# A change to a kernel

A Trainium2 kernel in Tile for eight cores. Each change is traced through the code before it is run; then its result is given, and at the end why.

## The inputs

From the reference program:

~~~python
kernel_name = 'mk_sandwich_d1_jaxref_r4_3895c6'
_drawn_inputs = setup_float32
def setup_float32(seed: int=0):
    np.random.seed(seed)
    _w = jnp.asarray
    def _L0_attn_setup():
        import jax, jax.numpy as jnp
        import numpy as np
        import math
        B, S, D = (4, 512, 256)
        H = 16
        HD = D // H
        DL = 64
        LAMBDA_DECAY = 0.01
        key = jax.random.key(0)
        ks = jax.random.split(key, 8)
        sc = lambda fan_in: 1.0 / math.sqrt(fan_in)
        return {'x': jax.random.normal(ks[0], (B, S, D), dtype=jnp.float32), 'W_q': jax.random.normal(ks[1], (D, D), dtype=jnp.float32) * sc(D), 'W_k': jax.random.normal(ks[2], (D, D), dtype=jnp.float32) * sc(D), 'W_v': jax.random.normal(ks[3], (D, D), dtype=jnp.float32) * sc(D), 'W_o': jax.random.normal(ks[4], (D, D), dtype=jnp.float32) * sc(D), 'W_down_kv': jax.random.normal(ks[5], (D, DL), dtype=jnp.float32) * sc(D), 'W_up_k': jax.random.normal(ks[6], (DL, D), dtype=jnp.float32) * sc(DL), 'W_up_v': jax.random.normal(ks[7], (DL, D), dtype=jnp.float32) * sc(DL)}
    _L0_attn_in = _L0_attn_setup()
    def _L0_ffn_setup():
        import jax, jax.numpy as jnp
        import numpy as np
        HIDDEN = 256
        N_ROUTED = 16
        N_SHARED = 2
        TOP_K = 2
        MID_R = HIDDEN // 4
        MID_S = HIDDEN // 2
        key = jax.random.key(0)
        ks = jax.random.split(key, 8)
        s = 0.02
        return {'x': jax.random.normal(ks[0], (2, 256, HIDDEN), dtype=jnp.float32), 'router_w': jax.random.normal(ks[1], (HIDDEN, N_ROUTED), dtype=jnp.float32) * s, 'wg_r': jax.random.normal(ks[2], (N_ROUTED, HIDDEN, MID_R), dtype=jnp.float32) * s, 'wu_r': jax.random.normal(ks[3], (N_ROUTED, HIDDEN, MID_R), dtype=jnp.float32) * s, 'wd_r': jax.random.normal(ks[4], (N_ROUTED, MID_R, HIDDEN), dtype=jnp.float32) * s, 'wg_s': jax.random.normal(ks[5], (N_SHARED, HIDDEN, MID_S), dtype=jnp.float32) * s, 'wu_s': jax.random.normal(ks[6], (N_SHARED, HIDDEN, MID_S), dtype=jnp.float32) * s, 'wd_s': jax.random.normal(ks[7], (N_SHARED, MID_S, HIDDEN), dtype=jnp.float32) * s}
    _L0_ffn_in = _L0_ffn_setup()
    _d = {'L0_attn_x': _L0_attn_in['x'], 'L0_attn_W_q': _L0_attn_in['W_q'], 'L0_attn_W_k': _L0_attn_in['W_k'], 'L0_attn_W_v': _L0_attn_in['W_v'], 'L0_attn_W_o': _L0_attn_in['W_o'], 'L0_attn_W_down_kv': _L0_attn_in['W_down_kv'], 'L0_attn_W_up_k': _L0_attn_in['W_up_k'], 'L0_attn_W_up_v': _L0_attn_in['W_up_v'], 'L0_ffn_router_w': _L0_ffn_in['router_w'], 'L0_ffn_wg_r': _L0_ffn_in['wg_r'], 'L0_ffn_wu_r': _L0_ffn_in['wu_r'], 'L0_ffn_wd_r': _L0_ffn_in['wd_r'], 'L0_ffn_wg_s': _L0_ffn_in['wg_s'], 'L0_ffn_wu_s': _L0_ffn_in['wu_s'], 'L0_ffn_wd_s': _L0_ffn_in['wd_s']}
    _x0 = _d['L0_attn_x']
    _d['L0_attn_x'] = jax.random.normal(jax.random.fold_in(jax.random.key(0), 1), (2, 2048, 256), dtype=_x0.dtype)
    del _x0
    return _d
def setup_float32(seed=0):
    import zlib
    import numpy as np
    out = dict(_drawn_inputs(seed))
    spreads = {}
    factors = {}
    for name, (base, spread) in spreads.items():
        noise = np.random.default_rng([zlib.crc32(name.encode()), seed]).standard_normal(out[name].shape)
        drawn = base * np.exp(spread * noise) if base else spread * noise
        out[name] = jnp.asarray(drawn.astype(out[name].dtype))
    for name, factor in factors.items():
        out[name] = (out[name] * factor).astype(out[name].dtype)
    return out
def setup_inputs():
    return {k: jnp.asarray(v).astype(jnp.bfloat16) for k, v in setup_float32(0).items()}
~~~

## The kernel

This version passes the check below.

~~~python
import math
from contextlib import ExitStack
import ml_dtypes
import numpy as np
import concourse.bass as bass
from concourse import mybir
F32 = mybir.dt.float32
BF = mybir.dt.bfloat16
U32 = mybir.dt.uint32
ALU = mybir.AluOpType
ACTF = mybir.ActivationFunctionType
AX = mybir.AxisListType
LAM = 0.01
EPS = 1e-5
def input_shard_spec():
    return {"L0_attn_x": ("core_a", None, None)}
def _tables():
    t = np.zeros((4, 128, 12), np.float32)
    lq = math.log(1.0 / 16.0)
    for c in range(4):
        for p in range(128):
            before = p % 32 < 16
            row = [-LAM, lq] if before else [LAM, -LAM * 511 + lq]
            row += [LAM, -LAM * 511] if before else [-LAM, 0.0]
            row += [math.exp(LAM * 511) if before else 0.0, 0.0 if before else math.exp(LAM * 511)]
            for r in (1, 2, 3):
                if c + r < 4:
                    row.append(0.0 if before else math.exp(-LAM * (512 * r - 511)))
                else:
                    row.append(math.exp(-LAM * (512 * (4 - r) - 511)) if before else 0.0)
            t[c, p, : len(row)] = row
    return t
def kernel(tc, ins, outs):
    nc = tc.nc
    np_bf = ml_dtypes.bfloat16
    x = ins["L0_attn_x"]
    out = outs[0]
    tab_d = nc.inline_tensor(_tables(), name="facs")
    ident_d = nc.inline_tensor(np.eye(128).astype(np_bf), name="ident_bf")
    identf_d = nc.inline_tensor(np.eye(128).astype(np.float32), name="ident_f32")
    jj, ii = np.meshgrid(np.arange(128), np.arange(128), indexing="ij")
    dm_d = nc.inline_tensor(np.exp(-2 * LAM * np.maximum(jj - ii, 0)).astype(np.float32), name="dmat")
    sel = np.zeros((16, 8, 128), np.float32)
    for m in range(8):
        sel[2 * m, m, :64] = 1
        sel[2 * m + 1, m, 64:] = 1
    sel_d = nc.inline_tensor(sel.reshape(16, 1024).astype(np_bf), name="selmat")
    with ExitStack() as es:
        wp = es.enter_context(tc.sbuf_pool(name="wp", bufs=1))
        sb = es.enter_context(tc.sbuf_pool(name="sb", bufs=2))
        pp = es.enter_context(tc.sbuf_pool(name="pp", bufs=4))
        work = [0.0]
        def mm(o, lhsT, rhs, **kw):
            k, m = lhsT.shape[0], lhsT.free_size() if hasattr(lhsT, "free_size") else int(np.prod(lhsT.shape[1:]))
            work[0] += int(np.prod(o.shape[1:])) * k / 128 * m / 128
            nc.tensor.matmul(o, lhsT=lhsT, rhs=rhs, **kw)
        def tr(o, i, idt):
            work[0] += int(np.prod(o.shape[1:])) * i.shape[0] / 128
            nc.tensor.transpose(o, i, idt)
        def W(shape, dt, name):
            return wp.tile(shape, dt, name=name)
        xs = [W([128, 4, 256], BF, f"x{r}") for r in range(4)]
        pid = nc.sync.partition_id()
        def load_x(r):
            nc.sync.dma_start(
                out=xs[r][:],
                in_=x[0, bass.ds(((pid + r) % 4) * 512, 512), :].rearrange("(a p) d -> p a d", p=128),
            )
        wk = W([128, 2, 256], BF, "wk")
        wv = W([128, 2, 256], BF, "wv")
        wq = W([128, 2, 256], BF, "wq")
        wd = W([128, 2, 64], BF, "wd")
        wuk = W([64, 256], BF, "wuk")
        wuv = W([64, 256], BF, "wuv")
        ident = W([128, 128], BF, "ident")
        identf = W([128, 128], F32, "identf")
        tab = W([128, 12], F32, "tab")
        dm = W([128, 1, 128], F32, "dm")
        load_x(0)
        nc.scalar.dma_start(out=wk[:], in_=ins["L0_attn_W_k"][:, :].rearrange("(k p) d -> p k d", p=128))
        nc.scalar.dma_start(out=wv[:], in_=ins["L0_attn_W_v"][:, :].rearrange("(k p) d -> p k d", p=128))
        nc.scalar.dma_start(out=ident[:], in_=ident_d[:, :])
        nc.sync.dma_start(
            out=tab[:], in_=tab_d[bass.ds(pid % 4, 1), :, :].rearrange("a p f -> p (a f)")
        )
        nc.scalar.dma_start(out=wd[:], in_=ins["L0_attn_W_down_kv"][:, :].rearrange("(k p) d -> p k d", p=128))
        nc.scalar.dma_start(out=wq[:], in_=ins["L0_attn_W_q"][:, :].rearrange("(k p) d -> p k d", p=128))
        nc.sync.dma_start(out=wuk[:], in_=ins["L0_attn_W_up_k"][:, :])
        nc.sync.dma_start(out=wuv[:], in_=ins["L0_attn_W_up_v"][:, :])
        load_x(1)
        nc.sync.dma_start(out=dm[:, 0, :], in_=dm_d[:, :])
        load_x(2)
        load_x(3)
        wo = W([128, 2, 256], BF, "wo")
        rw = W([128, 2, 16], BF, "rw")
        wg = W([128, 2, 1280], BF, "wg")
        wu = W([128, 2, 1280], BF, "wu")
        wdn = W([128, 10, 256], BF, "wdn")
        selt = W([16, 1024], BF, "selt")
        nc.sync.dma_start(out=identf[:], in_=identf_d[:, :])
        nc.sync.dma_start(out=wo[:], in_=ins["L0_attn_W_o"][:, :].rearrange("(k p) n -> p k n", p=128))
        nc.sync.dma_start(out=rw[:], in_=ins["L0_ffn_router_w"][:, :].rearrange("(k p) e -> p k e", p=128))
        for dst, r_, s_ in ((wg, "L0_ffn_wg_r", "L0_ffn_wg_s"), (wu, "L0_ffn_wu_r", "L0_ffn_wu_s")):
            for k in range(2):
                nc.sync.dma_start(
                    out=dst[:, k, 0:1024].rearrange("p (e m) -> p e m", m=64),
                    in_=ins[r_][:, k * 128 : (k + 1) * 128, :].rearrange("e p m -> p e m"),
                )
                nc.sync.dma_start(
                    out=dst[:, k, 1024:1280].rearrange("p (e m) -> p e m", m=128),
                    in_=ins[s_][:, k * 128 : (k + 1) * 128, :].rearrange("e p m -> p e m"),
                )
        nc.sync.dma_start(
            out=wdn[:, 0:8, :],
            in_=ins["L0_ffn_wd_r"][:, :, :].rearrange("e m d -> (e m) d").rearrange("(t p) d -> p t d", p=128),
        )
        nc.sync.dma_start(out=wdn[:, 8:10, :], in_=ins["L0_ffn_wd_s"][:, :, :].rearrange("n p d -> p n d"))
        nc.sync.dma_start(out=selt[:], in_=sel_d[:, :])
        es.enter_context(
            tc.manual_schedule(
                engines={
                    mybir.EngineType.PE,
                    mybir.EngineType.Activation,
                    mybir.EngineType.DVE,
                    mybir.EngineType.Pool,
                }
            )
        )
        zero = W([128, 128], BF, "zero")
        nc.gpsimd.memset(zero[:], 0.0)
        mhalf = W([128, 4], F32, "mhalf")
        nc.vector.memset(mhalf[:], -0.5)
        warm = W([128, 4], F32, "warm")
        io512 = W([128, 512], F32, "io512")
        nc.gpsimd.iota(io512[:], pattern=[[1, 512]], base=0, channel_multiplier=0, allow_small_or_imprecise_dtypes=True)
        io16 = io512[:, 0:16]
        facq = W([128, 512], F32, "facq")
        fack = W([128, 512], F32, "fack")
        vs = W([128, 16, 16, 32], BF, "vs")
        qs = W([128, 4, 512], BF, "qs")
        kp = W([128, 4, 512], BF, "kp")
        km = W([128, 4, 512], BF, "km")
        ko = W([128, 4, 3, 512], BF, "ko")
        def banks(pool):
            def get(dt=F32):
                return pool.tile([128, 512 if dt == F32 else 1024], dt, name="w", tag="w")[:]
            return get
        def dup(ap):
            p = ap.shape[0]
            n = ap.shape[1] // 16
            return ap.rearrange("p (h d) -> p h d", d=16).unsqueeze(2).to_broadcast([p, n, 2, 16])
        def stats(blocks, name):
            n = len(blocks)
            st = sb.tile([128, n, 6], F32, name=name + "st", tag=f"st{n}", bufs=4)
            mv = sb.tile([128, n, 2], F32, name=name + "mv", tag=f"mv{n}", bufs=8)
            for i in range(n):
                nc.vector.bn_stats(st[:, i, :], blocks[i])
            for i in range(n):
                nc.vector.bn_aggr(mv[:, i, :], st[:, i, :])
            ve = sb.tile([128, n], F32, name=name + "ve", tag=f"ve{n}", bufs=4)
            nc.vector.tensor_scalar(ve[:], mv[:, :, 1], EPS, None, op0=ALU.add)
            rs = sb.tile([128, n], F32, name=name + "rs", tag=f"rs{n}", bufs=8)
            nc.gpsimd.tensor_tensor(rs[:], ve[:], mhalf[:, 0:n], op=ALU.pow)
            return mv, rs
        xns = [W([128, 4, 256], BF, f"xn{r}") for r in range(4)]
        xnT = [W([128, 2, 512], BF, f"xnT{r}") for r in range(4)]
        xst = {}
        def x_stats(r, half):
            xst[r, half] = stats([xs[r][:, 2 * half + i, :] for i in range(2)], "x")
        def x_norm(r, a, eng):
            mv, rs = xst[r, a // 2]
            i = a % 2
            eng.tensor_scalar(
                xns[r][:, a, :], xs[r][:, a, :], mv[:, i, 0:1], rs[:, i : i + 1], op0=ALU.subtract, op1=ALU.mult
            )
        def x_trans(r, half, bk, copy):
            p = bk(BF)
            for k in range(2):
                for i in range(2):
                    a = 2 * half + i
                    tr(
                        p[:, k * 256 + i * 128 : k * 256 + i * 128 + 128], xns[r][:, a, k * 128 : (k + 1) * 128], ident[:]
                    )
            copy(
                xnT[r][:, :, half * 256 : half * 256 + 256],
                p[:, 0:512].rearrange("p (k n) -> p k n", k=2),
            )
        wck = W([128, 2, 512], BF, "wck")
        wcv = W([128, 2, 256], BF, "wcv")
        wqd = W([128, 2, 512], BF, "wqd")
        def proj(p, w, r, g, c0, c1):
            for k in range(2):
                mm(
                    p[:, 0 : c1 - c0],
                    lhsT=w[:, k, g * 128 : (g + 1) * 128],
                    rhs=xnT[r][:, k, c0:c1],
                    start=k == 0,
                    stop=k == 1,
                )
        def k_out(dst, p, c0, c1, col):
            nc.vector.scalar_tensor_tensor(
                dst, p, tab[:, col : col + 1], fack[:, c0:c1], op0=ALU.mult, op1=ALU.mult
            )
        def prep_k0(g, bk):
            p = bk()
            proj(p, wck, 0, g, 0, 512)
            k_out(kp[:, g, 0:256], p[:, 0:256], 0, 256, 4)
            k_out(km[:, g, 128:512], p[:, 128:512], 128, 512, 5)
        def prep_k0_rest(g, bk):
            p = bk()
            proj(p, wck, 0, g, 256, 512)
            k_out(kp[:, g, 256:512], p[:, 0:256], 256, 512, 4)
        def prep_k(r, g, bk):
            p = bk()
            proj(p, wck, r, g, 0, 512)
            k_out(ko[:, g, r - 1, :], p, 0, 512, 5 + r)
        def prep_q(g0, half, bk):
            p = bk()
            c = slice(half * 256, half * 256 + 256)
            for g in range(2):
                proj(p[:, g * 256 : (g + 1) * 256], wqd, 0, g0 + g, c.start, c.stop)
            nc.vector.tensor_tensor(
                qs[:, g0 : g0 + 2, c],
                p.rearrange("p (g n) -> p g n", g=2),
                facq[:, c].unsqueeze(1).to_broadcast([128, 2, 256]),
                op=ALU.mult,
            )
        def prep_v(r, half, bk, copy):
            p = bk()
            for a in range(4):
                for k in range(2):
                    mm(
                        p[:, a * 128 : (a + 1) * 128],
                        lhsT=xnT[r][:, k, a * 128 : (a + 1) * 128],
                        rhs=wcv[:, k, half * 128 : half * 128 + 128],
                        start=k == 0,
                        stop=k == 1,
                    )
            copy(
                vs[:, 4 * r : 4 * r + 4, 8 * half : 8 * half + 8, 0:16],
                p.rearrange("p (a h d) -> p a h d", a=4, d=16),
            )
        units = [
            [(a, g) for g in (0, 1) for a in (0, 1)],
            [(a, g) for g in (2, 3) for a in (0, 1)],
            [(2, g) for g in range(4)],
            [(3, g) for g in range(4)],
        ]
        order = []
        for u, pairs in enumerate(units):
            if u < 2:
                order += [(a, g, r, h) for r in range(4) for a, g in pairs for h in range(4)]
            else:
                order += [(a, g, r, h) for a, g in pairs for r in range(4) for h in range(4)]
        slot = {ag: (u, i) for u, pairs in enumerate(units) for i, ag in enumerate(pairs)}
        tiles = []
        while order:
            n = 3 - len(tiles) % 2
            tiles.append(order[:n])
            order = order[n:]
        accs = {}
        def qk(ps, t, ti):
            n = 3 - ti % 2
            s = ps.tile([128, n, 512], F32, name="s", tag=f"s{n}")
            pt = pp.tile([128, n, 512], BF, name="p", tag=f"p{n}")
            for kk in range(4):
                for i, (a, g, r, h) in enumerate(t):
                    rows = slice(32 * h, 32 * h + 32)
                    cols = slice(kk * 128, kk * 128 + 128)
                    if r == 0:
                        kt = (kp if kk <= a else km)[rows, g, cols]
                    else:
                        kt = ko[rows, g, r - 1, cols]
                    mm(
                        s[:, i, cols], lhsT=kt, rhs=qs[rows, g, a * 128 : (a + 1) * 128], start=True, stop=True
                    )
            own = [i for i, (a, g, r, h) in enumerate(t) if r == 0]
            while own:
                n = sum(1 for i in own if t[i][0] == t[own[0]][0])
                a, i = t[own[0]][0], own[0]
                v = s[:, i : i + n, a * 128 : (a + 1) * 128]
                nc.vector.tensor_tensor(v, v, dm[:].to_broadcast([128, n, 128]), op=ALU.mult)
                own = own[n:]
            nc.scalar.activation(pt[:, 0 : len(t), :], s[:, 0 : len(t), :], ACTF.Exp)
            return pt
        ready = {}
        def keep_warm(acc):
            for h in range(4):
                mm(
                    acc[32 * h : 32 * h + 32, :],
                    lhsT=zero[:, 0:32],
                    rhs=wck[:, 0, :],
                    start=False,
                    stop=False,
                    skip_group_check=True,
                )
        credit = [0.0]
        def pace():
            credit[0] = min(credit[0] + work[0] - 1200, 600)
            work[0] = 0
            if credit[0] < -256 and accs and not flushed[0]:
                keep_warm(accs[max(accs)])
                credit[0] += work[0]
                work[0] = 0
            flushed[0] = False
        ready = {}
        left = {u: 16 for u in range(4)}
        flushed = [False]
        def pv(t, pt, pool):
            for i, b in enumerate(t):
                a, g, r, h = b
                ready.setdefault((a, g, r), {})[h] = pt[:, i, :]
                if len(ready[a, g, r]) < 4:
                    continue
                u, c = slot[a, g]
                if u not in accs:
                    accs[u] = pool.tile([128, 512], F32, name="acc", tag="acc")
                    mm(accs[u][:], lhsT=zero[:], rhs=wck[:, 0, :], start=True, stop=False, skip_group_check=True)
                for kk in range(4):
                    for hh, p in ready[a, g, r].items():
                        mm(
                            accs[u][32 * hh : 32 * hh + 32, c * 128 : (c + 1) * 128],
                            lhsT=vs[:, 4 * r + kk, 4 * g + hh, :],
                            rhs=p[:, kk * 128 : (kk + 1) * 128],
                            start=False,
                            stop=(r, kk) == (3, 3),
                            skip_group_check=True,
                        )
                del ready[a, g, r]
                left[u] -= 1
                if u == 3 and r == 3:
                    yield u, [(a, g)]
                elif left[u] == 0:
                    flushed[0] = True
                    yield u, units[u]
        osb = [W([128, 256], BF, f"o_{a}") for a in range(4)]
        def norm(u, pairs, bk):
            c0, n = slot[pairs[0]][1], len(pairs)
            t = sb.tile([128, 512], F32, name="u", tag="u")
            nc.vector.tensor_copy(t[:, 0 : n * 128], accs[u][:, c0 * 128 : (c0 + n) * 128])
            yield
            p = bk()
            for i in range(n):
                tr(p[:, i * 128 : (i + 1) * 128], t[:, i * 128 : (i + 1) * 128], identf[:])
            v = p[:, 0 : n * 128].rearrange("p (h d) -> p h d", d=32)
            rc = sb.tile([128, 16], F32, name="rc", tag="rc")
            nc.vector.reciprocal(rc[:, 0 : 4 * n], v[:, :, 16])
            by = {}
            for i, (a, g) in enumerate(pairs):
                by.setdefault(a, []).append((i, g))
            for a, l in by.items():
                st = l[1][0] - l[0][0] if len(l) > 1 else 1
                m = len(l)
                i0, g0 = l[0]
                vv = p.rearrange("p (c h d) -> p c h d", h=4, d=32)[:, i0 : i0 + st * (m - 1) + 1 : st, :, 0:16]
                rr = rc[:].rearrange("p (c h) -> p c h", h=4)[:, i0 : i0 + st * (m - 1) + 1 : st, :]
                nc.vector.tensor_tensor(
                    osb[a][:, g0 * 64 : (g0 + m) * 64].rearrange("p (c h d) -> p c h d", h=4, d=16),
                    vv,
                    rr.unsqueeze(3).to_broadcast([128, m, 4, 16]),
                    op=ALU.mult,
                )
            yield
        def post(a, bk, tail):
            def T(shape, dt, name):
                return W(shape, dt, f"{name}_{a}")
            p = bk(BF)
            for k in range(2):
                tr(p[:, k * 128 : (k + 1) * 128], osb[a][:, k * 128 : (k + 1) * 128], ident[:])
            oT = T([128, 2, 128], BF, "oT")
            nc.vector.tensor_copy(oT[:].rearrange("p k n -> p (k n)"), p[:, 0:256])
            yield
            y = bk()[:, 0:256]
            for k in range(2):
                mm(y, lhsT=oT[:, k, :], rhs=wo[:, k, :], start=k == 0, stop=k == 1)
            mv1, rs1 = stats([y], "y")
            yield
            x1s = T([128, 256], F32, "x1s")
            nc.vector.scalar_tensor_tensor(x1s[:], y, rs1[:, 0:1], xs[0][:, a, :], op0=ALU.mult, op1=ALU.add)
            mv, rs = stats([x1s[:]], "z")
            yield
            x2 = T([128, 256], BF, "x2")
            nc.vector.tensor_scalar(x2[:], x1s[:], mv[:, 0, 0:1], rs[:, 0:1], op0=ALU.subtract, op1=ALU.mult)
            nb = T([128, 1], F32, "nb")
            nc.vector.tensor_tensor(nb[:], mv1[:, 0, 0:1], rs1[:, 0:1], op=ALU.mult)
            yield
            p = bk(BF)
            for k in range(2):
                tr(p[:, k * 128 : (k + 1) * 128], x2[:, k * 128 : (k + 1) * 128], ident[:])
            x2T = T([128, 2, 128], BF, "x2T")
            nc.vector.tensor_copy(x2T[:].rearrange("p k n -> p (k n)"), p[:, 0:256])
            yield
            def mid(w, m, cnt):
                p = bk()
                for i in range(cnt):
                    for k in range(2):
                        mm(
                            p[:, i * 128 : (i + 1) * 128],
                            lhsT=w[:, k, (m + i) * 128 : (m + i + 1) * 128],
                            rhs=x2T[:, k, :],
                            start=k == 0,
                            stop=k == 1,
                        )
                return p[:, 0 : cnt * 128]
            def gate(m, cnt):
                gp = mid(wg, m, cnt)
                w = cnt * 128
                th = sb.tile([128, 512], F32, name="th", tag="th")
                nc.scalar.activation(th[:, 0:w], gp, ACTF.Tanh, scale=0.5)
                t1 = sb.tile([128, 512], BF, name="t1", tag="t1")
                nc.vector.scalar_tensor_tensor(t1[:, 0:w], th[:, 0:w], 1.0, gp, op0=ALU.add, op1=ALU.mult)
                return t1[:, 0:w]
            hT = T([128, 10, 128], BF, "hT")
            lp = bk()[:, 0:16]
            for k in range(2):
                mm(lp, lhsT=x2T[:, k, :], rhs=rw[:, k, :], start=k == 0, stop=k == 1)
            mx = T([128, 1], F32, "mx")
            nc.vector.reduce_max(mx[:], lp, axis=AX.X)
            e = T([128, 16], F32, "e")
            nc.vector.tensor_scalar(e[:], lp, mx[:, 0:1], None, op0=ALU.subtract)
            nc.scalar.activation(e[:], e[:], ACTF.Exp)
            t1 = gate(8, 2)
            yield
            up = mid(wu, 8, 2)
            nc.vector.scalar_tensor_tensor(
                hT[:, 8:10, :].rearrange("p a n -> p (a n)"), t1, 0.5, up, op0=ALU.mult, op1=ALU.mult
            )
            top = T([128, 8], F32, "top")
            idx = T([128, 8], U32, "idx")
            sm = T([128, 1], F32, "sm")
            den = T([128, 1], F32, "den")
            idf = T([128, 2], F32, "idf")
            wt = T([128, 2], F32, "wt")
            nc.vector.max_with_indices(top[:], idx[:], e[:])
            nc.vector.reduce_sum(sm[:], e[:], axis=AX.X)
            nc.vector.reduce_sum(den[:], top[:, 0:2], axis=AX.X)
            nc.vector.tensor_copy(idf[:], idx[:, 0:2])
            if not tail:
                yield
            nc.vector.scalar_tensor_tensor(den[:], sm[:], 1e-9, den[:], op0=ALU.mult, op1=ALU.add)
            nc.vector.reciprocal(den[:], den[:])
            nc.vector.tensor_scalar(wt[:], top[:, 0:2], den[:, 0:1], 0.5, op0=ALU.mult, op1=ALU.mult)
            cb = T([128, 2, 16], BF, "cb")
            for j in range(2):
                nc.vector.tensor_scalar(
                    cb[:, j, :], io16, idf[:, j : j + 1], wt[:, j : j + 1], op0=ALU.is_equal, op1=ALU.mult
                )
            comb = T([128, 16], BF, "comb")
            nc.vector.tensor_tensor(comb[:], cb[:, 0, :], cb[:, 1, :], op=ALU.add)
            combT = T([16, 128], BF, "combT")
            yield
            t2s = []
            for m in (0, 4):
                t1 = gate(m, 4)
                if m == 4:
                    p = bk(BF)
                    tr(p[0:16, 0:128], comb[:], ident[:])
                    nc.vector.tensor_copy(combT[:], p[0:16, 0:128])
                yield
                up = mid(wu, m, 4)
                t2 = sb.tile([128, 512], BF, name="t2", tag=f"t2{m}")
                nc.vector.tensor_tensor(t2[:], t1, up, op=ALU.mult)
                t2s.append(t2)
                yield
            for m in (0, 4):
                cp = bk()
                for i in range(4):
                    mm(
                        cp[:, i * 128 : (i + 1) * 128],
                        lhsT=selt[:, (m + i) * 128 : (m + i + 1) * 128],
                        rhs=combT[:, :],
                        start=True,
                        stop=True,
                    )
                nc.vector.tensor_tensor(
                    hT[:, m : m + 4, :].rearrange("p a n -> p (a n)"), t2s[m // 4][:], cp, op=ALU.mult
                )
                yield
            y = bk()[:, 0:256]
            for j, m in enumerate((8, 9, 0, 1, 2, 3, 4, 5, 6, 7)):
                mm(y, lhsT=hT[:, m, :], rhs=wdn[:, m, :], start=j == 0, stop=j == 9)
                if j == 5:
                    yield
            mv2, rs2 = stats([y], "y")
            yield
            t0 = T([128, 256], F32, "t0")
            nc.vector.scalar_tensor_tensor(t0[:], y, rs2[:, 0:1], x1s[:], op0=ALU.mult, op1=ALU.add)
            nc.vector.scalar_tensor_tensor(nb[:], mv2[:, 0, 0:1], rs2[:, 0:1], nb[:], op0=ALU.mult, op1=ALU.add)
            fin = T([128, 256], BF, "fin")
            nc.vector.tensor_scalar(fin[:], t0[:], nb[:, 0:1], None, op0=ALU.subtract)
            every = T([128, 8, 256], BF, "every")
            with tc.collective(replica_groups=[list(range(8))], shared_outs=[every[:]], sems=1) as cc:
                (recv,) = cc.sems
                cc.remote_dma_broadcast_einops(every[:], fin[:], remote_sem=recv, repeat="R p f -> S p R f")
                cc.wait_inc(recv, 16, acquire=[every[:]])
            o = out[:, :, :].rearrange("z s d -> (z s) d").rearrange("(r a p) d -> p r a d", r=8, p=128)
            nc.sync.dma_start(out=o[:, :, a, :], in_=every[:])
            yield
        V, S, G = nc.vector, nc.scalar, nc.gpsimd
        with tc.psum_pool(name="pw", bufs=7) as pw:
            bk = banks(pw)
            S.activation(warm[:], mhalf[:], ACTF.Exp)
            pj = bk()
            def warmup(n):
                for _ in range(n):
                    mm(
                        pj[:, 0:256], lhsT=wk[:, 0, 0:128], rhs=wv[:, 0, :], start=True, stop=True, skip_group_check=True
                    )
            def wq_dup(k):
                S.copy(wqd[:, k, :].rearrange("p (h t d) -> p h t d", t=2, d=16), dup(wq[:, k, :]))
            wkvT = W([128, 2, 256], BF, "wkvT")
            p = bk()
            for dt_ in range(2):
                for k in range(2):
                    o = p[:, dt_ * 256 + k * 128 : dt_ * 256 + (k + 1) * 128]
                    mm(o, lhsT=wk[:, k, dt_ * 128 : (dt_ + 1) * 128], rhs=ident[:], start=True, stop=False)
                    mm(o, lhsT=wv[:, k, dt_ * 128 : (dt_ + 1) * 128], rhs=ident[:], start=False, stop=True)
            S.copy(wkvT[:].rearrange("p a b -> p (a b)"), p)
            S.activation(fack[:], io512[:], ACTF.Exp, bias=tab[:, 3:4], scale=tab[:, 2:3])
            x_stats(0, 0)
            x_stats(0, 1)
            wcT = W([64, 256], BF, "wcT")
            warmup(2)
            p = bk()
            for dt_ in range(2):
                mm(p[0:64, 0:256], lhsT=wd[:, dt_, :], rhs=wkvT[:, dt_, :], start=dt_ == 0, stop=dt_ == 1)
            S.copy(wcT[:], p[0:64, 0:256])
            S.activation(facq[:], io512[:], ACTF.Exp, bias=tab[:, 1:2], scale=tab[:, 0:1])
            warmup(2)
            pw0, pw1, pwv = bk(), bk(), bk()
            mm(pw0, lhsT=wcT[:, 0:128], rhs=dup(wuk[:]), start=True, stop=True)
            mm(pw1, lhsT=wcT[:, 128:256], rhs=dup(wuk[:]), start=True, stop=True)
            S.copy(wck[:, 0, :], pw0)
            for a in range(4):
                x_norm(0, a, V)
            wq_dup(0)
            x_trans(0, 0, bk, S.copy)
            S.copy(wck[:, 1, :], pw1)
            x_trans(0, 1, bk, V.tensor_copy)
            for k in range(2):
                mm(
                    pwv[:, k * 256 : (k + 1) * 256], lhsT=wcT[:, k * 128 : (k + 1) * 128], rhs=wuv[:], start=True, stop=True
                )
            wq_dup(1)
            G.memset(vs[:, 0:4, :, 16:32], 1.0)
            x_stats(1, 0)
            prep_k0(0, bk)
            prep_q(0, 0, bk)
            for _ in range(3):
                mm(pj, lhsT=zero[:], rhs=wck[:, 0, :], start=True, stop=True, skip_group_check=True)
            x_stats(1, 1)
            S.copy(wcv[:].rearrange("p k n -> p (k n)"), pwv)
        for a in range(4):
            x_norm(1, a, G)
        G.memset(vs[:, 4:8, :, 16:32], 1.0)
        bg = []
        def at(pos, f, *args):
            bg.append((pos, lambda: f(*args)))
        def chain(*gs):
            for g_ in gs:
                yield from g_
        def one(pool, tag):
            def get(dt=F32):
                return pool.tile([128, 512 if dt == F32 else 1024], dt, name=tag, tag=tag)[:]
            return get
        gens = []
        pend = []
        def drain():
            t, pt = pend.pop(0)
            for u, pairs in pv(t, pt, ps):
                nrm = norm(u, pairs, one(ps, "m0"))
                next(nrm)
                gens.append(nrm)
                if u == 1:
                    gens[-1] = chain(nrm, post(0, one(ps, "m0"), False))
                    gens.append(post(1, one(ps, "m1"), False))
                elif u == 2:
                    gens[-1] = chain(nrm, post(2, one(ps, "m0"), False))
        def step(i):
            if len(gens) > i and next(gens[i], 1) == 1:
                gens.pop(i)
        with tc.psum_pool(name="ps", bufs=1, reuse_waits="tile") as ps:
            turn = [0]
            def bk(dt=F32):
                turn[0] ^= 1
                return one(ps, f"m{turn[0]}")(dt)
            def x_half(r, half):
                x_stats(r, half)
                for a in range(2):
                    x_norm(r, 2 * half + a, G)
                if half:
                    G.memset(vs[:, 4 * r : 4 * r + 4, :, 16:32], 1.0)
            VC = V.tensor_copy
            at(0, prep_k0, 1, bk)
            at(1, prep_v, 0, 0, bk, VC)
            for r in (1, 2, 3):
                b = 6.4 * r
                if r < 3:
                    at(b - 5, x_half, r + 1, 0)
                    at(b - 4, x_half, r + 1, 1)
                at(b - 4.4, x_trans, r, 0, bk, VC)
                at(b - 3.4, x_trans, r, 1, bk, VC)
                at(b - 2.4, prep_k, r, 0, bk)
                at(b - 1, prep_k, r, 1, bk)
                at(b + 0.2, prep_v, r, 0, bk, VC)
            at(18, prep_q, 2, 0, bk)
            at(20, prep_k0, 2, bk)
            at(22, prep_k0, 3, bk)
            at(24, prep_v, 0, 1, bk, VC)
            for r in (1, 2, 3):
                b = 25.6 + 6.4 * r
                at(b - 4.4, prep_k, r, 2, bk)
                at(b - 2.4, prep_k, r, 3, bk)
                at(b - 0.5, prep_v, r, 1, bk, VC)
            for g in range(4):
                at(42 + 2 * g, prep_k0_rest, g, bk)
            for g in range(2):
                at(43 + 2 * g, prep_q, 2 * g, 1, bk)
            bg.sort(key=lambda e: e[0])
            for ti, t in enumerate(tiles):
                pend.append((t, qk(ps, t, ti)))
                while bg and bg[0][0] <= ti:
                    bg.pop(0)[1]()
                step(0)
                if ti % 2:
                    step(1)
                if len(pend) > 2:
                    drain()
                pace()
            while pend:
                drain()
            for gen in gens:
                for _ in gen:
                    pass
        with tc.psum_pool(name="pt", bufs=7, reuse_waits="tile") as ptail:
            for _ in post(3, banks(ptail), True):
                pass
~~~

## The check

Each version is built for the chip and then run in the instruction-level simulator with its race detector on. The run must end, and the outputs must be finite and agree with the reference within bounds. A version can fail by a data race, a semaphore race, a deadlock, NaN or inf, wrong values, a read of memory that it has not written, or a refusal by the build. The simulator fills memory that was never written with NaN and refuses most reads of bytes that still belong to an earlier tile. Tile gives a tile its slot at its first write; tiles of one tag take their slots in the order in which the code first writes them, while other ready work may be reordered; a deadlock over slots is found when the kernel is built.

## Change 1, to the kernel above

~~~diff
--- before.py
+++ after.py
@@ -361,35 +361,72 @@
                     op=ALU.mult,
                 )
             yield
-        def post(a, bk, tail):
+        xnb, x2Ts, es_ = {}, {}, {}
+        def front(blocks, bk):
+            def each(f):
+                return [f(a) for a in blocks]
+            def T(a, shape, dt, name):
+                return W(shape, dt, f"{name}_{a}")
+            def o_t(a):
+                p = bk(BF)
+                for k in range(2):
+                    tr(p[:, k * 128 : (k + 1) * 128], osb[a][:, k * 128 : (k + 1) * 128], ident[:])
+                oT = T(a, [128, 2, 128], BF, "oT")
+                nc.vector.tensor_copy(oT[:].rearrange("p k n -> p (k n)"), p[:, 0:256])
+                return oT
+            oTs = each(o_t)
+            yield
+            def w_o(oT):
+                y = bk()[:, 0:256]
+                for k in range(2):
+                    mm(y, lhsT=oT[:, k, :], rhs=wo[:, k, :], start=k == 0, stop=k == 1)
+                return y, stats([y], "y")
+            ys = [w_o(t) for t in oTs]
+            m1 = {a: t[1] for a, t in zip(blocks, ys)}
+            yield
+            zs = []
+            for a, (y, (mv1, rs1)) in zip(blocks, ys):
+                x1s = T(a, [128, 256], F32, "x1s")
+                nc.vector.scalar_tensor_tensor(x1s[:], y, rs1[:, 0:1], xs[0][:, a, :], op0=ALU.mult, op1=ALU.add)
+                zs.append((x1s, stats([x1s[:]], "z")))
+            del ys, y
+            yield
+            x2s = []
+            for a, (x1s, (mv, rs)) in zip(blocks, zs):
+                x2 = T(a, [128, 256], BF, "x2")
+                nc.vector.tensor_scalar(x2[:], x1s[:], mv[:, 0, 0:1], rs[:, 0:1], op0=ALU.subtract, op1=ALU.mult)
+                x2s.append(x2)
+                mvs1[a] = T(a, [128, 1], F32, "m1")
+                nc.vector.tensor_tensor(mvs1[a][:], m1[a][0][:, 0, 0:1], m1[a][1][:, 0:1], op=ALU.mult)
+                xnb[a] = x1s
+            yield
+            def x_t(a, x2):
+                p = bk(BF)
+                for k in range(2):
+                    tr(p[:, k * 128 : (k + 1) * 128], x2[:, k * 128 : (k + 1) * 128], ident[:])
+                x2T = T(a, [128, 2, 128], BF, "x2T")
+                nc.vector.tensor_copy(x2T[:].rearrange("p k n -> p (k n)"), p[:, 0:256])
+                x2Ts[a] = x2T
+            for a, x2 in zip(blocks, x2s):
+                x_t(a, x2)
+            yield
+            def logits(a):
+                lp = bk()[:, 0:16]
+                for k in range(2):
+                    mm(lp, lhsT=x2Ts[a][:, k, :], rhs=rw[:, k, :], start=k == 0, stop=k == 1)
+                mx = T(a, [128, 1], F32, "mx")
+                nc.vector.reduce_max(mx[:], lp, axis=AX.X)
+                e = T(a, [128, 16], F32, "e")
+                nc.vector.tensor_scalar(e[:], lp, mx[:, 0:1], None, op0=ALU.subtract)
+                nc.scalar.activation(e[:], e[:], ACTF.Exp)
+                es_[a] = e
+            each(logits)
+            yield
+        mvs1 = {}
+        def ffn(a, bk):
             def T(shape, dt, name):
                 return W(shape, dt, f"{name}_{a}")
-            p = bk(BF)
-            for k in range(2):
-                tr(p[:, k * 128 : (k + 1) * 128], osb[a][:, k * 128 : (k + 1) * 128], ident[:])
-            oT = T([128, 2, 128], BF, "oT")
-            nc.vector.tensor_copy(oT[:].rearrange("p k n -> p (k n)"), p[:, 0:256])
-            yield
-            y = bk()[:, 0:256]
-            for k in range(2):
-                mm(y, lhsT=oT[:, k, :], rhs=wo[:, k, :], start=k == 0, stop=k == 1)
-            mv1, rs1 = stats([y], "y")
-            yield
-            x1s = T([128, 256], F32, "x1s")
-            nc.vector.scalar_tensor_tensor(x1s[:], y, rs1[:, 0:1], xs[0][:, a, :], op0=ALU.mult, op1=ALU.add)
-            mv, rs = stats([x1s[:]], "z")
-            yield
-            x2 = T([128, 256], BF, "x2")
-            nc.vector.tensor_scalar(x2[:], x1s[:], mv[:, 0, 0:1], rs[:, 0:1], op0=ALU.subtract, op1=ALU.mult)
-            nb = T([128, 1], F32, "nb")
-            nc.vector.tensor_tensor(nb[:], mv1[:, 0, 0:1], rs1[:, 0:1], op=ALU.mult)
-            yield
-            p = bk(BF)
-            for k in range(2):
-                tr(p[:, k * 128 : (k + 1) * 128], x2[:, k * 128 : (k + 1) * 128], ident[:])
-            x2T = T([128, 2, 128], BF, "x2T")
-            nc.vector.tensor_copy(x2T[:].rearrange("p k n -> p (k n)"), p[:, 0:256])
-            yield
+            x1s, x2T, e = xnb[a], x2Ts[a], es_[a]
             def mid(w, m, cnt):
                 p = bk()
                 for i in range(cnt):
@@ -401,30 +438,21 @@
                             start=k == 0,
                             stop=k == 1,
                         )
-                return p[:, 0 : cnt * 128]
+                return p
             def gate(m, cnt):
-                gp = mid(wg, m, cnt)
-                w = cnt * 128
+                gp = mid(wg, m, cnt)[:, 0 : cnt * 128]
                 th = sb.tile([128, 512], F32, name="th", tag="th")
-                nc.scalar.activation(th[:, 0:w], gp, ACTF.Tanh, scale=0.5)
+                nc.scalar.activation(th[:, 0 : cnt * 128], gp, ACTF.Tanh, scale=0.5)
+                return gp, th
+            def silu2(gp, th):
+                w = gp.shape[1]
                 t1 = sb.tile([128, 512], BF, name="t1", tag="t1")
                 nc.vector.scalar_tensor_tensor(t1[:, 0:w], th[:, 0:w], 1.0, gp, op0=ALU.add, op1=ALU.mult)
-                return t1[:, 0:w]
+                return t1
             hT = T([128, 10, 128], BF, "hT")
-            lp = bk()[:, 0:16]
-            for k in range(2):
-                mm(lp, lhsT=x2T[:, k, :], rhs=rw[:, k, :], start=k == 0, stop=k == 1)
-            mx = T([128, 1], F32, "mx")
-            nc.vector.reduce_max(mx[:], lp, axis=AX.X)
-            e = T([128, 16], F32, "e")
-            nc.vector.tensor_scalar(e[:], lp, mx[:, 0:1], None, op0=ALU.subtract)
-            nc.scalar.activation(e[:], e[:], ACTF.Exp)
-            t1 = gate(8, 2)
-            yield
-            up = mid(wu, 8, 2)
-            nc.vector.scalar_tensor_tensor(
-                hT[:, 8:10, :].rearrange("p a n -> p (a n)"), t1, 0.5, up, op0=ALU.mult, op1=ALU.mult
-            )
+            def hv(m, cnt):
+                return hT[:, m : m + cnt, :].rearrange("p a n -> p (a n)")
+            g0 = gate(0, 4)
             top = T([128, 8], F32, "top")
             idx = T([128, 8], U32, "idx")
             sm = T([128, 1], F32, "sm")
@@ -435,34 +463,42 @@
             nc.vector.reduce_sum(sm[:], e[:], axis=AX.X)
             nc.vector.reduce_sum(den[:], top[:, 0:2], axis=AX.X)
             nc.vector.tensor_copy(idf[:], idx[:, 0:2])
-            if not tail:
-                yield
             nc.vector.scalar_tensor_tensor(den[:], sm[:], 1e-9, den[:], op0=ALU.mult, op1=ALU.add)
+            yield
+            u0 = mid(wu, 0, 4)
+            t1 = silu2(*g0)
+            yield
+            g4 = gate(4, 4)
+            del g0
+            t20 = sb.tile([128, 512], BF, name="t20", tag="t20")
+            nc.vector.tensor_tensor(t20[:], t1[:], u0, op=ALU.mult)
+            del u0
+            yield
+            u4 = mid(wu, 4, 4)
+            t1 = silu2(*g4)
             nc.vector.reciprocal(den[:], den[:])
             nc.vector.tensor_scalar(wt[:], top[:, 0:2], den[:, 0:1], 0.5, op0=ALU.mult, op1=ALU.mult)
-            cb = T([128, 2, 16], BF, "cb")
+            cb = T([128, 2, 16], F32, "cb")
             for j in range(2):
                 nc.vector.tensor_scalar(
                     cb[:, j, :], io16, idf[:, j : j + 1], wt[:, j : j + 1], op0=ALU.is_equal, op1=ALU.mult
                 )
-            comb = T([128, 16], BF, "comb")
+            comb = T([128, 16], F32, "comb")
             nc.vector.tensor_tensor(comb[:], cb[:, 0, :], cb[:, 1, :], op=ALU.add)
+            yield
+            g8 = gate(8, 2)
+            del g4
+            t24 = sb.tile([128, 512], BF, name="t24", tag="t24")
+            nc.vector.tensor_tensor(t24[:], t1[:], u4, op=ALU.mult)
+            del u4
+            yield
+            u8 = mid(wu, 8, 2)
+            tr(u8[0:16, 256:384], comb[:], identf[:])
             combT = T([16, 128], BF, "combT")
-            yield
-            t2s = []
-            for m in (0, 4):
-                t1 = gate(m, 4)
-                if m == 4:
-                    p = bk(BF)
-                    tr(p[0:16, 0:128], comb[:], ident[:])
-                    nc.vector.tensor_copy(combT[:], p[0:16, 0:128])
-                yield
-                up = mid(wu, m, 4)
-                t2 = sb.tile([128, 512], BF, name="t2", tag=f"t2{m}")
-                nc.vector.tensor_tensor(t2[:], t1, up, op=ALU.mult)
-                t2s.append(t2)
-                yield
-            for m in (0, 4):
+            nc.vector.tensor_copy(combT[:], u8[0:16, 256:384])
+            t1 = silu2(*g8)
+            yield
+            def spread(m):
                 cp = bk()
                 for i in range(4):
                     mm(
@@ -472,20 +508,30 @@
                         start=True,
                         stop=True,
                     )
-                nc.vector.tensor_tensor(
-                    hT[:, m : m + 4, :].rearrange("p a n -> p (a n)"), t2s[m // 4][:], cp, op=ALU.mult
-                )
-                yield
+                return cp
+            del g8
+            c0 = spread(0)
+            nc.vector.scalar_tensor_tensor(hv(8, 2), t1[:, 0:256], 0.5, u8[:, 0:256], op0=ALU.mult, op1=ALU.mult)
+            del u8
+            yield
+            c4 = spread(4)
+            nc.vector.tensor_tensor(hv(0, 4), t20[:], c0, op=ALU.mult)
+            del c0
+            yield
             y = bk()[:, 0:256]
-            for j, m in enumerate((8, 9, 0, 1, 2, 3, 4, 5, 6, 7)):
-                mm(y, lhsT=hT[:, m, :], rhs=wdn[:, m, :], start=j == 0, stop=j == 9)
-                if j == 5:
-                    yield
+            for j, m in enumerate((8, 9, 0, 1, 2, 3)):
+                mm(y, lhsT=hT[:, m, :], rhs=wdn[:, m, :], start=j == 0, stop=False)
+            nc.vector.tensor_tensor(hv(4, 4), t24[:], c4, op=ALU.mult)
+            del c4
+            yield
+            for m in (4, 5, 6, 7):
+                mm(y, lhsT=hT[:, m, :], rhs=wdn[:, m, :], start=False, stop=m == 7)
             mv2, rs2 = stats([y], "y")
             yield
             t0 = T([128, 256], F32, "t0")
             nc.vector.scalar_tensor_tensor(t0[:], y, rs2[:, 0:1], x1s[:], op0=ALU.mult, op1=ALU.add)
-            nc.vector.scalar_tensor_tensor(nb[:], mv2[:, 0, 0:1], rs2[:, 0:1], nb[:], op0=ALU.mult, op1=ALU.add)
+            nb = T([128, 1], F32, "nb")
+            nc.vector.scalar_tensor_tensor(nb[:], mv2[:, 0, 0:1], rs2[:, 0:1], mvs1[a][:], op0=ALU.mult, op1=ALU.add)
             fin = T([128, 256], BF, "fin")
             nc.vector.tensor_scalar(fin[:], t0[:], nb[:, 0:1], None, op0=ALU.subtract)
             every = T([128, 8, 256], BF, "every")
@@ -568,22 +614,22 @@
         def drain():
             t, pt = pend.pop(0)
             for u, pairs in pv(t, pt, ps):
-                nrm = norm(u, pairs, one(ps, "m0"))
+                nrm = norm(u, pairs, mbank)
                 next(nrm)
                 gens.append(nrm)
                 if u == 1:
-                    gens[-1] = chain(nrm, post(0, one(ps, "m0"), False))
-                    gens.append(post(1, one(ps, "m1"), False))
+                    gens.append(chain(front([0, 1], mbank), ffn(0, mbank), ffn(1, mbank)))
                 elif u == 2:
-                    gens[-1] = chain(nrm, post(2, one(ps, "m0"), False))
-        def step(i):
-            if len(gens) > i and next(gens[i], 1) == 1:
-                gens.pop(i)
+                    gens.append(chain(front([2], mbank), ffn(2, mbank)))
+        def step():
+            while gens and next(gens[0], 1) == 1:
+                gens.pop(0)
+        turn = [0]
+        def mbank(dt=F32):
+            turn[0] ^= 1
+            return one(ps, f"m{turn[0]}")(dt)
+        bk = mbank
         with tc.psum_pool(name="ps", bufs=1, reuse_waits="tile") as ps:
-            turn = [0]
-            def bk(dt=F32):
-                turn[0] ^= 1
-                return one(ps, f"m{turn[0]}")(dt)
             def x_half(r, half):
                 x_stats(r, half)
                 for a in range(2):
@@ -621,9 +667,7 @@
                 pend.append((t, qk(ps, t, ti)))
                 while bg and bg[0][0] <= ti:
                     bg.pop(0)[1]()
-                step(0)
-                if ti % 2:
-                    step(1)
+                step()
                 if len(pend) > 2:
                     drain()
                 pace()
@@ -633,5 +677,5 @@
                 for _ in gen:
                     pass
         with tc.psum_pool(name="pt", bufs=7, reuse_waits="tile") as ptail:
-            for _ in post(3, banks(ptail), True):
+            for _ in chain(front([3], banks(ptail)), ffn(3, banks(ptail))):
                 pass
~~~

### Trace

1. The diff, hunk by hunk.
   - `post` becomes `front(blocks, bk)` plus `ffn(a, bk)`. `front` handles several blocks per step and uses tiles `oT`, `x1s`, `x2`, `m1`, `x2T`, `mx`, `e`. Results cross over in the dicts `xnb`, `x2Ts`, `es_`, `mvs1`.
   - `mid` returns the whole bank. `gate` is split into `gate` and `silu2`. The router logits move to `front`.
   - The FFN is software-pipelined in the order g0, u0, g4, u4, g8, u8, c0, c4, y. `cb` and `comb` become F32, and `comb` is transposed with `identf` into `u8[0:16, 256:384]`.
   - The down projection stays split across a yield, and `nb` is allocated at the end.
   - `drain` puts all norms and chains in one list `gens`. `step()` advances only `gens[0]`, once per tile. `mbank` alternates tags `m0` and `m1` for everyone.
   - The tail becomes `chain(front([3], ...), ffn(3, ...))`.

2. Names. `mvs1 = {}` stands after `def front`, but it is bound before any call. `mbank` closes over `ps`, which is bound when the `with` opens. `turn` and `bk = mbank` precede their uses. `del ys, y` deletes a loop variable that exists. `xnb[a]` and `x2Ts[a]` are filled by `front` before `ffn(a)` starts, because `chain` runs them in order. In W names, `m1_0` and the like collide with nothing printed.

3. New operands. `tr(u8[0:16, 256:384], comb[:], identf[:])` is F32 in, F32 out, [128,16] to [16,128], inside the 2 KiB bank `u8`, whose columns 0:256 hold finished sums. The Trainium skill's PSUM page says a `first_mm` write clears bits over the bank but not data, so columns 0:256 survive. `combT` is written as BF by a DVE copy before `spread` reads it. Values and shapes hold.

4. Do `m0`/`m1` holders outlive a second allocation? In `front([0, 1])`, two `y` banks are live over a yield and both are read in the next step before `x_t` takes any bank. In `ffn`, with A and B alternating:
   - g0 in A and u0 in B; `silu2(*g0)` reads A, then g4 takes A.
   - `t20` reads B, then u4 takes B; `silu2(*g4)` reads A, then g8 takes A.
   - `t24` reads B, then u8 takes B; `silu2(*g8)` reads A, then c0 takes A.
   - `hv(8, 2)` reads B, then c4 takes B; `hv(0, 4)` reads A, then y takes A; `hv(4, 4)` reads B.
   - The final `y` read comes before the next `ffn` takes its second bank.

   Background jobs also use `mbank`. The last entry is `at(42 + 2 * g, ...)`, position 48, so all are gone before a front starts (step 5). Norm's `p = bk()` is used up within one step. The bank chain closes.

5. Tile numbering. Tile sizes alternate 3, 2, so tiles 0..n hold about 2.5 blocks each. Iteration ti drains tile ti-2, after `step()`.
   - Unit 0 ends at block 64. Tiles 0..24 hold 63, so it is tile 25, drained at 27.
   - Unit 1 ends at block 128. Tiles 0..50 hold 26*3+25*2 = 128, so it is drained at 52.
   - Unit 2 ends at block 192. Tiles 0..75 hold 190, so it is tile 76, drained at 78.
   - In unit 3 a norm is yielded per g: block 208 is tile 82 (42*3+41*2 = 208), drained at 84. Block 224 is tile 89 (0..88 hold 223), drained at 91. Block 240 is tile 95 (48*3+48*2 = 240), drained at 97. Block 256 is tile 102, drained after the loop.

6. SBUF tag `u`. `t = sb.tile([128, 512], F32, name="u", tag="u")` has no `bufs`, so it takes 2 from `sb`. Its write is in norm's first part, run by `next(nrm)` inside `drain`. Its readers, `tr(p[...], t[...], identf[:])`, are in norm's second part, run by `step()` when that norm heads `gens`. Question: can three be written before the first of them is read?

7. When norms reach the head of the single queue:
   - norm0: first part 27, second part 28, gone at 29.
   - norm1: first part 52, second part 53. At 54 it ends and the chain for blocks 0 and 1 starts.
   - `front` has 6 yields (o_t, w_o, x1s, x2, x_t, logits): 54..59.
   - `ffn` has 11 yields (den, g0 silu, t20, comb, t24, u8, hv8, hv0, hv4, stats, final): `ffn(0)` takes 60..70 and `ffn(1)` 71..81.
   - At 82 the chain ends and norm2's second part runs (first part 78). At 83 the chain for block 2 starts: front 83..88, `ffn(2)` 89..99.
   - At 100 it ends, and norm3_0's second part runs.

8. Allocations of tag `u`, in order: norm0, norm1, norm2 (78), norm3_0 (84), norm3_1 (91), norm3_2 (97), norm3_3.
   - norm3_0 at 84 needs norm1's slot, read at 53: free.
   - norm3_1 at 91 needs norm2's slot, read at 82: free.
   - norm3_2 at 97 needs norm3_0's slot, whose transposes are issued only at 100. The suspicion does not close.

   The two live tiles at 97 are norm3_0 and norm3_1, neither yet read in code order.

9. Could the engines sort this out? `tc.manual_schedule` names PE and DVE, so both keep code order. DVE's copy `nc.vector.tensor_copy(t[:, ...], accs[u][...])` at 97 waits for PE's transposes of iteration 100. On PE, ahead of those, stand iteration 99's `mm` with `hT[:, m, :]` for m in 4..7. They need `hv(4, 4)`, written by DVE in step 98, behind the blocked copy. PE waits on DVE and DVE waits on PE. The QK/PV work that lies between adds further links through `dm` multiplies on DVE. The cycle does not depend on timing.

10. Did the earlier arrangement meet this? There `step(1)` also advanced `gens[1]` at odd ti. The unit-3 norm added at about 84 sat behind only the block 2 chain, at index 1, and was transposed within a few tiles. Removing `step(1)` and serializing blocks 0, 1 and 2 is what stretches the gap from a few iterations to 16.

11. Remaining rings. `th` and `t1` have two slots, and each is consumed by the next step or the one after. `t20` and `t24` are read before the next `ffn` writes them. Tag `mv1` has 8 buffers; between block 0's y statistics and the `m1` product only four are taken. `acc` is copied out in `drain` before its next first write. None of these closes a cycle.

12. Weighing: the arithmetic, banks and names look sound. The one fault is the third outstanding `u` tile: norm3_2's first write at 97 needs norm3_0's slot, whose only readers come at 100 on an in-order queue. It arises on every schedule, and the build's slot ordering should find it before any value is computed. The forecast is a deadlock.

Verdict before the run: it deadlocks (chance of passing: 4 in 100).

### Result

The version deadlocked.

~~~text
concourse.bass_interp.DeadlockException: Deadlock detected!
Tile u_3459 (needed by I-3460, InstTensorCopy from kernel.py::340) is waiting for a slot of tag 'u' (without tag= or offset=, a tile's tag is its name) of pool 'sb' (bufs=2); all of that tag's slots are held by u_3004, u_3252.
If the tiles on a line above must be live at the same time, raise bufs= for their tag or give some of them another tag.
Core 0, ins I-3482, InstBNStats from kernel.py::157 deadlocked waiting for instruction I-3460, InstTensorCopy from kernel.py::340 to start in instruction I-3482
Core 0, ins I-3483, InstBNStatsAggregate from kernel.py::159 deadlocked waiting for instruction I-3482, InstBNStats from kernel.py::157 to complete in instruction I-3483
Core 0, ins I-3485, InstTensorScalarPtr from kernel.py::161 deadlocked waiting for instruction I-3483, InstBNStatsAggregate from kernel.py::159 to complete in instruction I-3485
Core 0, ins I-3487, InstTensorTensor from kernel.py::163 deadlocked waiting for instruction I-3485, InstTensorScalarPtr from kernel.py::161 to complete in instruction I-3487
Core 0, ins I-3500, InstTensorScalarPtr from kernel.py::532 deadlocked waiting for instruction I-3487, InstTensorTensor from kernel.py::163 to complete in instruction I-3500
Core 0, ins I-3500, InstTensorScalarPtr from kernel.py::532 deadlocked waiting for instruction I-3482, InstBNStats from kernel.py::157 to start in instruction I-3500
Core 0, ins I-3500, InstTensorScalarPtr from kernel.py::532 deadlocked waiting for instruction I-3485, InstTensorScalarPtr from kernel.py::161 to start in instruction I-3500
Core 0, ins I-3502, InstTensorScalarPtr from kernel.py::534 deadlocked waiting for instruction I-3483, InstBNStatsAggregate from kernel.py::159 to complete in instruction I-3502
Core 0, ins I-3502, InstTensorScalarPtr from kernel.py::534 deadlocked waiting for instruction I-3487, InstTensorTensor from kernel.py::163 to complete in instruction I-3502
[cut]
~~~

## Trying a fix

Step 8 found it: u_3459 is the `u` tile of norm3_2, written by I-3460, and u_3004 and u_3252 are those of norm3_0 and norm3_1. A repair must hold all three; a third buffer does so and keeps the single queue. The message is cut.

~~~diff
--- before.py
+++ after.py
@@ -337,5 +337,5 @@
         def norm(u, pairs, bk):
             c0, n = slot[pairs[0]][1], len(pairs)
-            t = sb.tile([128, 512], F32, name="u", tag="u")
+            t = sb.tile([128, 512], F32, name="u", tag="u", bufs=3)
             nc.vector.tensor_copy(t[:, 0 : n * 128], accs[u][:, c0 * 128 : (c0 + n) * 128])
             yield
~~~

With three slots, norm3_2 takes the slot of norm2, whose transposes are issued at iteration 82, well before 97. norm3_3 comes after the loop and takes the slot of norm3_0, whose transposes stand at iteration 100. The buffer adds 2 KiB per partition to roughly 187 KiB or less, which fits. The remaining risk is a fault hidden behind this one, in the alternating `m0` and `m1` banks or the tail; recounting them shows none. Chance of passing: 90 in 100.

The patched version passed the check.

The run confirms that a third buffer for `u` suffices and that the check finds no second fault behind the first. It was not run on a chip, and it does not test the PE link. The patch cures the fault, keeps the single queue and gives up 2 KiB per partition. "A repair must hold all three" is false: running the transposes of norm3_0 before the third copy would free its slot as well. For example, `step()` could advance the norms of unit 3 ahead of the chain for block 2, which would give up part of the single queue; this was not tried.

## Why change 1 failed

The message states the rule: a tile waits while all slots of its tag are held. Before the change, `step(1)` ran the transposes of norm3_0 and norm3_1 at 85 and 93, before the third copy at 97. The printed lines do not name the PE side. The blocked copy reads `accs[3]`. Likely the PV matmuls drained at 99, or an earlier `keep_warm`, which write that bank after the copy in code order, wait for it and stand ahead of the transposes on PE.

On a chip. The build stops while the instructions are being ordered, so no program exists and nothing reaches a chip.

The trace in hindsight. The forecast of a deadlock was right. Steps 6 to 8 decided it, and their recounted tiles hold. The patched version passed with three buffers, as the count of three waiting norms predicts.

Step 9 explains the PE link wrongly. "iteration 99's `mm`" is iteration 98's by the trace's own count. "They need `hv(4, 4)`, written by DVE in step 98, behind the blocked copy" is false: it is issued at 97, before that tile's `drain`, so ahead of the copy. "adds further links through `dm` multiplies on DVE" is false too: the last blocks with r = 0 are in tiles 96 and 97, whose `qk` precedes the copy. The likely link, writes to `accs[3]`, was missed.

Step 10 holds: there the last of the three norms was transposed at 99, two tiles after its copy.

To carry over. When background generators are merged into one queue, count for each rotating tag how many tiles are written outside the queue, as in `drain`, before the queue reaches the first one's readers. Compare that with `bufs`, then find the in-order instruction that keeps those readers from running.
